# A change to a kernel

A Trainium2 kernel in raw Bass. Each change is traced through the code before it is run; then its result is given, and at the end why.

## The inputs

From the reference program:

~~~python
kernel_name = 'mk_adj_preln_d1_adj_r2_0ad647'
_drawn_inputs = setup_inputs
def setup_inputs(seed: int=0):
    np.random.seed(seed)
    _w = jnp.asarray
    def _rec_inputs():
        import jax
        import jax.numpy as jnp
        _gk = jax.random.key(seed)
        x = 7.22e-05 + 1 * jax.random.normal(jax.random.fold_in(_gk, 1), (64, 128, 1024), jnp.float32)
        _a = jax.random.bernoulli(jax.random.fold_in(_gk, 2), 0.0625, (128, 128))
        _a = jnp.logical_or(_a, jnp.swapaxes(_a, -1, -2))
        _a = jnp.logical_or(_a, jnp.eye(128, dtype=bool))
        _af = _a.astype(jnp.float32)
        _af = _af * jax.random.uniform(jax.random.fold_in(_gk, 3), (128, 128), jnp.float32, 0.05, 0.27663)
        adj = _af
        return (x, adj)
    x, adj = _rec_inputs()
    def _L0_gnn_setup():
        import jax, jax.numpy as jnp
        import numpy as np
        N, B, T = (1024, 16, 128)
        key = jax.random.key(seed)
        k1, k2, k3, k4 = jax.random.split(key, 4)
        x = jax.random.normal(k1, (B, T, N), dtype=jnp.float32)
        weight = jax.random.normal(k2, (T, T), dtype=jnp.float32) * (1.0 / np.sqrt(T))
        bias = jax.random.normal(k3, (T,), dtype=jnp.float32) * 0.01
        u = jax.random.uniform(k4, (N * N, 2), dtype=jnp.float32, minval=1e-06, maxval=1.0 - 1e-06)
        gumbel = -jnp.log(-jnp.log(u))
        return {'x': x, 'weight': weight, 'bias': bias, 'gumbel': gumbel}
    _L0_gnn_all = _L0_gnn_setup()
    _L0_gnn_in = {k: v for k, v in _L0_gnn_all.items() if k in ('bias', 'gumbel')}
    del _L0_gnn_all
    return {'x': x, 'adj': adj, 'L0_gnn_bias': _L0_gnn_in['bias'], 'L0_gnn_gumbel': _L0_gnn_in['gumbel']}
def setup_inputs(seed=0):
    import zlib
    import numpy as np
    out = dict(_drawn_inputs(seed))
    spreads = {}
    factors = {'L0_gnn_bias': 8.0, 'L0_gnn_gumbel': 12.466}
    for name, (base, spread) in spreads.items():
        noise = np.random.default_rng([zlib.crc32(name.encode()), seed]).standard_normal(out[name].shape)
        drawn = base * np.exp(spread * noise) if base else spread * noise
        out[name] = jnp.asarray(drawn.astype(out[name].dtype))
    for name, factor in factors.items():
        out[name] = (out[name] * factor).astype(out[name].dtype)
    return out
~~~

## The kernel

This version passes the check below. Parts that the changes do not touch are left out, as marked.

~~~python
from contextlib import ExitStack
import concourse.bass as bass
from concourse import mybir
FP32 = mybir.dt.float32
BF16 = mybir.dt.bfloat16
FP16 = mybir.dt.float16
# ... lines 7 to 13 stand in the diff
    HALF = 512
    QUARTER = 256
    PAIRS = B // 2
    EPS = 1e-5
    GROUP = 4
    ROUNDS = PAIRS // GROUP
    KEPT = 2 * ROUNDS
    XPAIRS = 8
    FOURS = XPAIRS // 2
    HPAIRS = 4
    LATE = 2
    QUADS = PAIRS // 2
    SPILLED = [0, 2] + list(range(GROUP, PAIRS - GROUP, GROUP))
    AHEAD = [1, 3]
    LATE_PAIRS = [PAIRS - 2, PAIRS - 1]
    ORDER = (LATE_PAIRS + AHEAD + SPILLED
# ... lines 30 to 37 left out
    HSLOTS = 3
    XSLOTS = 3
    RING = 3
    gum = gumbel.rearrange("(c p d) k -> c p (d k)", c=C, p=128)
    bias_col = bias.rearrange("(p a) -> p a", a=1)
    ctx = ExitStack()
    with ctx:
        def sb(name, shape, dt=FP32):
            return ctx.enter_context(nc.sbuf_tensor(name, shape, dt))
        def sem(name):
            return ctx.enter_context(nc.semaphore(name))
        ident = sb("ident", [128, 128])
        identb = sb("identb", [128, 128], BF16)
        identh = sb("identh", [128, 128], FP16)
        ones = sb("ones", [128, 128])
        w_sb = sb("w_sb", [128, T])
        bias_sb = sb("bias_sb", [128, 1])
# ... lines 55 to 60 left out
        node = sb("node", [128, 10, C])
        dmax = sb("dmax", [128, 4])
        main = sb("main", [128, 27136])
        bmem = sb("bmem", [128, 49 * HALF])
        def view(tile, at, size):
# ... lines 66 to 71 stand in the diff
        kept = view(bmem, 0, KEPT * N).rearrange("p (k n) -> p k n", k=KEPT)
        above = view(bmem, 0, C * N).rearrange("p (c n) -> p c n", c=C)
        graph = above
        adj = view(main, 4 * N, 4 * N).bitcast(BF16).rearrange("p (c n) -> p c n", c=C)
        nmask = view(main, 8 * N, 4 * N).bitcast(BF16).rearrange("p (c n) -> p c n", c=C)
        GSLOTS = 4
        gin = view(bmem, 16 * N + HALF, GSLOTS * 2 * N).rearrange("p (s n k) -> p s n k", s=GSLOTS, k=2)
        right = view(main, 12 * N, 2 * N).bitcast(FP16)
        KC = C // 2
        FROM = [max(i + 1, KC) for i in range(C)]
# ... lines 82 to 87 left out
        ring = view(main, 19 * N, RING * N).rearrange("p (s k n) -> p s k n", s=RING, k=4)
        u_keep = view(main, 22 * N, 7 * QUARTER)
        v_keep = view(main, 22 * N + 7 * QUARTER, 7 * QUARTER)
        first_two = view(main, 22 * N + 14 * QUARTER, HALF)
        both = view(main, 22 * N + 16 * QUARTER, QUARTER)
        spill = nc.dram_tensor("spill", [KEPT // 2, 128, 2 * N], FP32)
        ps = ctx.enter_context(nc.psum_tensor("ps", [128, 8, HALF], FP32))
        def bank(k, n=1):
            return ps[:, k:k + n, :].rearrange("p k n -> p (k n)")
# ... lines 97 to 114 left out
        def quarters(tile):
            return {(i, j): tile[:, i, QUARTER * j:QUARTER * (j + 1)] for i in range(2) for j in range(2)}
        def a_block(quad, i, j):
            return factor[:, quad % 2, 2 * i:2 * i + 2, HALF * j:HALF * (j + 1)]
# ... lines 119 to 124 stand in the diff
        def piece(slot, b):
            if b == 3:
                return ps[:, ZBANK, QUARTER * ON_Y[slot]:QUARTER * ON_Y[slot] + QUARTER]
            return ps[:, (YBANK if ON_Y[slot] else XBANK) + b, :]
        def done(quad, slot, b):
            return 28 * quad + 4 * slot + b + 1
        def result(quad, i, j):
            at = (2 * quad + i) % XSLOTS
            return xres[:, at, :, HALF * j:HALF * (j + 1)]
        def twice(piece_):
            return piece_.unsqueeze(1).to_broadcast([128, 2, QUARTER])
        small = bank(7)[:, 0:24].rearrange("p (k c b) -> p k c b", k=2, c=3)
        s_const = sem("s_const")
        s_in = sem("s_in")
        s_x = [sem(f"s_x{k}") for k in range(XPAIRS)]
        SINGLE = 3
        s_x_first = [sem(f"s_x_first{k}") for k in range(SINGLE)]
# ... lines 142 to 157 left out
        s_dve = sem("s_dve")
        s_sum = sem("s_sum")
        s_sq = sem("s_sq")
        s_col = sem("s_col")
# ... lines 162 to 171 left out
        s_tr = sem("s_tr")
        s_sym = sem("s_sym")
        s_nm = sem("s_nm")
# ... lines 175 to 180 stand in the diff
        s_csq = sem("s_csq")
        s_lsq = sem("s_lsq")
        s_mask = sem("s_mask")
# ... lines 184 to 189 left out
        s_inner = sem("s_inner")
        s_spill = [sem(f"s_spill{k}") for k in range(KEPT // 2)]
        s_back = sem("s_back")
        s_res = [sem(f"s_res{k}") for k in range(XSLOTS)]
# ... lines 194 to 199 left out
        s_prod = sem("s_prod")
        s_zero = sem("s_zero")
        s_ycopy = sem("s_ycopy")
        s_ukeep = sem("s_ukeep")
        s_vkeep = sem("s_vkeep")
        s_first2 = sem("s_first2")
        s_fin = sem("s_fin")
        s_g22 = sem("s_g22")
# ... lines 208 to 213 stand in the diff
            if not isinstance(value, int) or value > 0:
                eng.wait_ge(s, value)
        def rounds_to_last(eng, count, body):
# ... lines 217 to 224 left out
        def blk(j):
            return slice(128 * j, 128 * j + 128)
        def half(j):
            return slice(HALF * j, HALF * j + HALF)
        def squares(i, c0, c1):
            return bank((0, 2, 6, 4, 0, 2, 4, 0)[i], 2)[:, c0:c1]
        def first_col(i):
            return 0 if i < KC else 128 * i
        def turned(i):
            return ps[:, 6 + i % 2, :].bitcast(FP16)
        PSUM3 = (6, 2, 4)
        def chunks(quad):
            if quad + 1 not in WEIGHED:
                return ()
# ... lines 239 to 246 stand in the diff
                             ).then_inc(s_spill[g], 16)
            for p in range(PAIRS):
                if p >= XPAIRS:
                    sp.wait_ge(s_h, 2 * (p - XPAIRS) + 2)
# ... lines 251 to 256 stand in the diff
            def load_gumbel(i):
                sp.dma_start(gin[:, i % GSLOTS, :, :].rearrange("p n k -> p (n k)"), gum[i, :, :]
                             ).then_inc(s_g[i % GSLOTS], 16)
# ... lines 260 to 264 left out
            for i in range(GSLOTS, C):
                sp.wait_ge(s_above, i - GSLOTS + 1)
# ... lines 267 to 269 left out
            def load_h(j):
                if j >= HSLOTS:
                    sp.wait_ge(s_chunk, 2 * (j - HSLOTS) + 2)
                sp.dma_start(hbuf[:, j % HSLOTS, :], x[STREAM[j], :, :]).then_inc(s_hload[j % HSLOTS], 16)
            def load_res(i):
                if i >= XSLOTS:
                    sp.wait_ge(s_st[i % XSLOTS], 16 * (i // XSLOTS))
# ... lines 277 to 282 stand in the diff
                    sp.wait_ge(s_low, 16 * quad + 16)
                else:
                    sp.wait_ge(s_pool, 8 * quad + 8)
                sp.dma_start(out[2 * ORDER[i]:2 * ORDER[i] + 2, :, :].rearrange("b t n -> t b n"),
                             xres[:, i % XSLOTS, :, :]).then_inc(s_st[i % XSLOTS], 16)
            sp.wait_ge(s_sum, 2)
# ... lines 289 to 297 stand in the diff
                        g = 2 * (quad + 1 - LOADED[0]) + k
                        sp.wait_ge(s_spill[g], 16)
                        sp.dma_start(factor[:, (quad + 1) % 2, 2 * k:2 * k + 2, :].rearrange("p b n -> p (b n)"),
                                     spill[g, :, :]).then_inc(s_back, 16)
                if quad:
                    store(2 * quad - 2)
# ... lines 304 to 306 left out
                if quad:
                    store(2 * quad - 1)
                    load_res(2 * quad + 1)
                for m in range(3):
                    j = 4 * turn + 3 + m
                    if quad + 1 in WEIGHED and j < len(STREAM):
                        load_h(j)
# ... lines 314 to 322 stand in the diff
            pool.memset(eps_sb[:, :], EPS / 4).then_inc(s_const, 1)
            pool.memset(hsum[:, :], 0.0).then_inc(s_const, 1)
            pool.wait_ge(s_const, 3)
            pool.affine_select(out=ident[:, :], in_=ones[:, :], compare_op=ALU.is_equal, fill=0.0, base=0,
                               pattern=[[-1, 128]], channel_multiplier=1).then_inc(s_const, 1)
            pool.wait_ge(s_const, 4)
            pool.tensor_copy(identb[:, :], ident[:, :]).then_inc(s_const, 1)
            pool.tensor_copy(identh[:, :], ident[:, :]).then_inc(s_const, 1)
            def add_even(r):
                for k in range(XPAIRS):
                    pair = r * XPAIRS + k
                    pool.wait_ge(s_h, pair * 2 + 1)
                    wait(pool, s_even, pair)
                    pool.tensor_tensor(hsum[:, :], hsum[:, :], h1[:, k % HPAIRS, 0, :], ALU.add).then_inc(s_even, 1)
            rounds(pool, PAIRS // XPAIRS, add_even)
# ... lines 338 to 343 left out
            for i in range(1, C - 3):
                pool.wait_ge(s_edge, i + 1)
                if i > 1:
# ... lines 347 to 354 stand in the diff
            def finish_here(quad, j):
                y = result(quad, 0, j)
                n = 8 * quad + 4 * j
# ... lines 358 to 360 left out
                pool.tensor_tensor(both, first_two[:, 0:QUARTER], first_two[:, QUARTER:HALF], ALU.add
                                   ).then_inc(s_pool, 1)
                pool.wait_ge(s_fin, 8 * quad + 4 * j + 4)
                add(y[:, 0, 0:QUARTER], first_two[:, 0:QUARTER], n)
# ... lines 365 to 370 stand in the diff
        @block.scalar
        def _(act):
            act.wait_ge(s_const, 2)
            act.activation(dmax[:, 3:4], eps_sb[:, :], ACT.Sqrt)
            def std(g, turn, b0=0, b1=4):
# ... lines 376 to 386 stand in the diff
            def first(r):
                start = isinstance(r, int) and r == 0
                end = isinstance(r, int) and r > 0
                for g in range(FOURS):
                    four = r * FOURS + g
                    if g or not start:
                        relu((2 * g - 2) % XPAIRS, r * XPAIRS + 2 * g - 2, four - 1)
                    if end and g == FOURS - 1:
                        std(g, four, 0, 2)
                    else:
                        std(g, four)
                    if g or not start:
                        relu((2 * g - 1) % XPAIRS, r * XPAIRS + 2 * g - 1, four - 1)
# ... lines 400 to 405 left out
            def keep(g, b):
                n = g * 2 + b
                act.wait_ge(s_hw, n + 1)
# ... lines 409 to 416 stand in the diff
                act.activation(wide[:, half(f)], hsum[:, half(f)], ACT.Square, scale=1.0 / B).then_inc(s_sq, 1)
            def keep_late(n, first_bank):
                act.wait_ge(s_late_hw, n + 1)
                act.activation(factor[:, 0, n, :], bank(first_bank, 2), ACT.Copy).then_inc(s_late, 1)
            keep_late(0, 2)
            act.wait_ge(s_guard, 1)
            act.activation(node[:, 1, :], node[:, 0, :], ACT.Sqrt).then_inc(s_root, 1)
            keep_late(1, 4)
            keep_late(2, 0)
            def relu_of(j):
                at, n = j % HSLOTS, STREAM[j]
# ... lines 428 to 435 stand in the diff
                if i:
                    act.wait_ge(s_cnt, i)
                act.activation(hsum[:, :], nmask[:, i, :], ACT.Copy, accum_out=node[:, 6, i:i + 1]
# ... lines 439 to 441 left out
            def square_right(i):
                if i < C - 1:
                    act.wait_ge(s_right, i + 1)
                act.activation(squares(i, first_col(i), N), squares(i, first_col(i), N), ACT.Square).then_inc(s_csq, 1)
            def square_left(i, j0, j1):
                act.wait_ge(s_left, i - KC + 1)
                act.activation(squares(i, 128 * j0, 128 * j1), turned(i)[:, 128 * j0:128 * j1], ACT.Square
                               ).then_inc(s_lsq, 1)
            for i in range(C):
                act.wait_ge(s_com, i + 1)
                if i < C - 1:
                    act.activation(right[:, RIGHT[i]:RIGHT[i + 1]], squares(i, 128 * FROM[i], N), ACT.Copy
                                   ).then_inc(s_right, 1)
                if i == C - 1:
                    square_left(i, 0, KC)
                    square_left(i, KC, i)
# ... lines 458 to 463 stand in the diff
                if bias:
                    act.activation(to[:, 0:QUARTER], from_[:, 0:QUARTER], ACT.Identity, bias=bias_sb[:, :])
                    act.activation(to[:, QUARTER:HALF], from_[:, QUARTER:HALF], ACT.Copy).then_inc(s, 1)
                else:
                    act.activation(to, from_, ACT.Copy).then_inc(s, 1)
# ... lines 469 to 479 left out
            for f in range(2):
                act.wait_ge(s_rep, 3 + f)
                act.activation(columns[:, half(f)], ps[:, 1 + f, :], ACT.Copy).then_inc(s_repc, 1)
            weigh(0, AFTER)
            def copy_y(quad, b):
                act.wait_ge(s_prod, done(quad, 0, b))
# ... lines 486 to 492 left out
            def keep_first_two(quad, slot, before):
                act.wait_ge(s_prod, done(quad, slot, 0))
                if before > 0:
                    act.wait_ge(s_pool, before)
                source = piece(slot, 0)
                act.activation(first_two[:, 0:QUARTER], source[:, 0:QUARTER], ACT.Identity, bias=bias_sb[:, :]
                               ).then_inc(s_first2, 1)
                act.activation(first_two[:, QUARTER:HALF], source[:, QUARTER:HALF], ACT.Copy).then_inc(s_first2, 1)
            def keep_bank(quad, slot, b, to, before, s):
                act.wait_ge(s_prod, done(quad, slot, b))
                if b == 0 and before > 0:
                    act.wait_ge(s_low, before)
                width = QUARTER if b == 3 else HALF
                move(to[:, HALF * b:HALF * b + width], piece(slot, b), b == 0, s)
            for quad in range(QUADS):
# ... lines 508 to 513 left out
                for b in range(4):
                    keep_bank(quad, 2, b, u_keep, 16 * quad, s_ukeep)
                    weigh(quad, (2, b))
                for b in range(4):
                    keep_bank(quad, 3, b, v_keep, 16 * quad - 8, s_vkeep)
                    weigh(quad, (3, b))
                weigh(quad, (4, 1))
                weigh(quad, (5, 1))
                keep_first_two(quad, 5, 8 * quad + 4)
                weigh(quad, (6, 1))
# ... lines 524 to 530 stand in the diff
            def aggregate(g, b0=0, b1=4):
                for b in range(b0, b1):
                    last = dve.bn_aggr(mv[:, g % 2, b, :], stats[:, g % 2, b, :])
                last.then_inc(s_mv, 1)
            def invert(g, turn, b0=0, b1=4):
                half, _, _, inv, *_ = rows(g, b0, b1)
                dve.wait_ge(s_std, turn + 1)
                dve.reciprocal(inv, half).then_inc(s_inv, 1)
            def quotient(g, turn, b0=0, b1=4):
                _, quot, _, inv, _, var = rows(g, b0, b1)
# ... lines 541 to 552 left out
            def set_rstd(g, turn, b0=0, b1=4):
                dve.wait_ge(s_newton, turn + 1)
                _, _, std_, again, *_ = rows(g, b0, b1)
                dve.reciprocal(rstd[:, batches(turn, b0, b1)], std_).then_inc(s_rstd, 1)
                dve.reciprocal(again, std_).then_inc(s_rstd, 1)
            def set_shift(g, turn, b0=0, b1=4):
                _, _, _, again, mean, _ = rows(g, b0, b1)
                dve.wait_ge(s_rstd, turn * 2 + 2)
                dve.scalar_tensor_tensor(out=shift[:, batches(turn, b0, b1)], in0=mean, scalar=-1.0, in1=again,
                                         op0=ALU.mult, op1=ALU.mult).then_inc(s_row, 1)
            def whole_chain(g, turn, b0=0, b1=4):
                invert(g, turn, b0, b1)
                quotient(g, turn, b0, b1)
                newton(g, turn, b0, b1)
                set_rstd(g, turn, b0, b1)
                set_shift(g, turn, b0, b1)
            def first(r):
                start = isinstance(r, int) and r == 0
                end = isinstance(r, int) and r > 0
# ... lines 572 to 578 stand in the diff
                            dve.wait_ge(s_x[k] if b else s_x_first[k], 16)
                        elif f == b == 0:
                            dve.wait_ge(s_x[k], (r + 1) * 16)
                        return dve.bn_stats(stats[:, g % 2, c // 2, 6 * f:6 * f + 6], xin[:, k, b, half(f)])
                    if at_once:
                        dve.wait_ge(s_bn, four)
                        aggregate(g - 1)
                        long_step(0)
                        whole_chain(g - 1, four - 1)
                        for c in range(1, 7):
                            if end and g == FOURS - 1 and c == 4:
                                dve.wait_ge(s_bn, four + 1)
# ... lines 591 to 597 left out
                    else:
                        long_step(0)
                        if before:
                            dve.wait_ge(s_bn, four)
# ... lines 602 to 626 left out
            def step(ins):
                chain[0] += 1
                ins.then_inc(s_dve, 1)
                dve.wait_ge(s_dve, chain[0])
# ... lines 631 to 648 left out
            dve.wait_ge(s_even, PAIRS)
            for f in range(2):
                dve.wait_ge(s_last_half if f == 0 else s_odd, PAIRS if f else 1)
                dve.tensor_tensor(hsum[:, half(f)], ps[:, f, :], hsum[:, half(f)], ALU.add).then_inc(s_sum, 1)
# ... lines 653 to 655 left out
            dve.tensor_scalar(node[:, 0, :], ps[:, 6, 0:C], 1e-24, None, ALU.max).then_inc(s_guard, 1)
            inverse_root(1, 1.0 / B)
            diagonal()
            for f in range(2):
                dve.wait_ge(s_rep, f + 1)
                dve.tensor_tensor(hsum[:, half(f)], ps[:, 6 + f, :], hsum[:, half(f)], ALU.mult).then_inc(s_unit, 1)
# ... lines 662 to 669 left out
            def outer_sums(quad):
                a11, a21, a22 = (a_block(quad, i, j) for i, j in ((0, 0), (1, 0), (1, 1)))
                ready(quad, True, 0)
                dve.tensor_tensor(sum1, a21, a22, ALU.add).then_inc(s_outer, 1)
                dve.tensor_tensor(a21, a11, a21, ALU.subtract).then_inc(s_outer, 1)
                dve.wait_ge(s_outer, 4 * quad + 1)
                dve.tensor_tensor(sum2, sum1, a11, ALU.subtract).then_inc(s_outer, 1)
            def outer_last(quad):
                dve.wait_ge(s_prod, done(quad, 2, 3))
                dve.tensor_tensor(sum2, a_block(quad, 0, 1), sum2, ALU.subtract).then_inc(s_outer, 1)
# ... lines 680 to 688 stand in the diff
                    elif slot in (2, 4):
                        dve.wait_ge(s_outer, 4 * quad + 3)
                    elif slot == 5:
                        dve.wait_ge(s_outer, 4 * quad + 4)
                    dve.tensor_tensor(s1, q[1, 0], q[1, 1], ALU.add).then_inc(s_comb, 1)
                elif k == 1:
                    dve.tensor_tensor(s3, q[0, 0], q[1, 0], ALU.subtract).then_inc(s_comb, 1)
                elif k == 2:
                    dve.wait_ge(s_comb, 4 * n + 1)
                    dve.tensor_tensor(s2, s1, q[0, 0], ALU.subtract).then_inc(s_comb, 1)
                else:
                    dve.wait_ge(s_comb, 4 * n + 3)
                    dve.tensor_tensor(s4, q[0, 1], s2, ALU.subtract).then_inc(s_comb, 1)
            def inner_sums(quad, slot):
                for k in range(4):
                    inner_sum(quad, slot, k)
            for i in range(C):
                if i < GSLOTS:
                    dve.wait_ge(s_above, i + 1)
                else:
# ... lines 709 to 715 stand in the diff
                dve.tensor_tensor(nmask[:, i, :], ps[:, 4 + i % 2, :].bitcast(BF16), adj[:, i, :], ALU.max
# ... lines 717 to 725 stand in the diff
                    if i >= KC:
                        dve.wait_ge(s_lsq, i - KC + 1 + f)
                    if i < C - 1 or f:
                        dve.wait_ge(s_csq, i + 1)
                        diag = squares(i, 128 * i, 128 * i + 128)
                        own = adj[:, i, blk(i)]
                        dve.scalar_tensor_tensor(out=own, in0=diag, scalar=1.0, in1=own, op0=ALU.is_gt,
                                                 op1=ALU.mult).then_inc(s_mask, 1)
# ... lines 734 to 744 stand in the diff
            step(dve.tensor_tensor(node[:, 5, :], node[:, 5, :], node[:, 8, :], ALU.mult))
            dve.tensor_scalar(node[:, 9, :], node[:, 5, :], dmax[:, 2:3], None, ALU.mult).then_inc(s_rows, 1)
            diagonal()
            dve.wait_ge(s_bits, 1)
            dve.memset(piece(0, 3), 0.0).then_inc(s_zero, 1)
            dve.wait_ge(s_rows, 1)
            made = [0]
            def scaled(i, f):
                dve.scalar_tensor_tensor(out=graph[:, i, half(f)], in0=graph[:, i, half(f)],
                                         scalar=node[:, 9, i:i + 1], in1=columns[:, half(f)],
                                         op0=ALU.mult, op1=ALU.mult).then_inc(s_scaled, 1)
                made[0] += 1
            def minus(to, a, b, after):
                dve.wait_ge(s_scaled, after)
                dve.tensor_tensor(to, a, b, ALU.subtract).then_inc(s_scaled, 1)
                made[0] += 1
                return made[0]
            def inner_of(q):
# ... lines 763 to 765 left out
                one = minus(t1, b[0, 1], b[0, 0], made[0] if t1 is b[0, 1] else start)
                two = minus(t2, b[1, 1], t1, one)
                dve.wait_ge(s_scaled, two)
                dve.tensor_tensor(t4, b[1, 0], t2, ALU.subtract).then_inc(s_inner, 1)
# ... lines 770 to 804 left out
            def finish(quad, j):
# ... lines 806 to 808 left out
                dve.wait_ge(s_res[2 * quad % XSLOTS], 16 * (2 * quad // XSLOTS + 1))
                dve.wait_ge(s_prod, done(quad, slot, 3))
                dve.tensor_tensor(y[:, 1, 0:QUARTER], piece(slot, 3), y[:, 1, 0:QUARTER], ALU.add
                                  ).then_inc(s_fin, 1)
                if not j:
                    dve.wait_ge(s_fin, n + 1)
                    dve.memset(piece(slot, 3), 0.0).then_inc(s_zero, 1)
                dve.tensor_tensor(y[:, 0, :], piece(slot, 2), y[:, 0, :], ALU.add).then_inc(s_fin, 1)
                dve.wait_ge(s_fin, n + 2)
                five, seven = (piece(slot, 1)[:, QUARTER * c:QUARTER * (c + 1)] for c in range(2))
                dve.tensor_tensor(y[:, :, QUARTER:HALF], twice(five), y[:, :, QUARTER:HALF], ALU.add
                                  ).then_inc(s_fin, 1)
                dve.wait_ge(s_fin, n + 3)
                low = y[:, 1, :].rearrange("p (k n) -> p k n", k=2)
                dve.tensor_tensor(low, twice(seven), low, ALU.add).then_inc(s_fin, 1)
            def add_kept(quad, slot, to, copied, s):
                for b in range(4):
                    at = to[:, HALF * b:HALF * b + (QUARTER if b == 3 else HALF)]
# ... lines 827 to 836 stand in the diff
                dve.wait_ge(made, 4 * quad + 4)
                dve.wait_ge(s_res[(2 * quad + 1) % XSLOTS], 16 * ((2 * quad + 1) // XSLOTS + 1))
                add(ch[1], ch[0])
                add(y[:, 0, :], kept_[:, 4 * QUARTER:6 * QUARTER])
                dve.wait_ge(s_low, n + 1)
                add(ch[3], ch[1])
                add(y[:, 1, 0:QUARTER], ch[6])
                dve.wait_ge(s_low, n + 2)
                add(y[:, :, QUARTER:HALF], twice(ch[2]))
                add(y[:, 0, 0:QUARTER], ch[0])
# ... lines 847 to 882 stand in the diff
            pe.wait_ge(s_in, 32)
            def times_weight(h, first_bank):
                for c in range(C):
                    last = pe.matmul(ps[:, first_bank + c // 4, blk(c % 4)], h[:, blk(c)], w_sb[:, :],
                                     start=True, stop=True)
                return last
            def late_times_weight(n, first_bank):
                pair = PAIRS - LATE + n // 2
                times_weight(h1[:, pair % HPAIRS, n % 2, :], first_bank).then_inc(s_late_hw, 1)
            def first(r):
                start = isinstance(r, int) and r == 0
                end = isinstance(r, int) and r > 0
# ... lines 895 to 898 left out
                for k in range(XPAIRS):
                    pair = r * XPAIRS + k
                    pe.wait_ge(s_h, pair * 2 + 2)
                    for f in range(2):
                        last = pe.matmul(ps[:, f, :], ident[:, :], h1[:, k % HPAIRS, 1, half(f)],
                                         start=start and k == 0, stop=True, skip_group_check=True)
                        if end and k == XPAIRS - 1 and f == 0:
                            last.then_inc(s_last_half, 1)
                    last.then_inc(s_odd, 1)
# ... lines 908 to 921 left out
            def column_sums(b):
                for j in range(C):
                    if j % KC == 0:
                        pe.wait_ge(s_sq, j // KC + 1)
                    last = pe.matmul(ps[:, b, j:j + 1], wide[:, blk(j)], ones[:, 0:1], start=True, stop=True)
                last.then_inc(s_col, 1)
            def replicate(first_bank, before):
                for j in range(C):
                    pe.wait_ge(s_diag, before + j + 1)
                    last = pe.matmul(ps[:, first_bank + j // 4, blk(j % 4)], ones[:, :], wide[:, blk(j)],
                                     start=True, stop=True)
                    if j % 4 == 3:
                        last.then_inc(s_rep, 1)
# ... lines 935 to 938 left out
            for i in range(C):
# ... lines 940 to 943 left out
                for f in range(2):
                    if i == 0:
                        pe.wait_ge(s_unit, f + 1)
                    last = pe.matmul(ps[:, PSUM3[i % 3] + f, :], hsum[:, blk(i)], hsum[:, half(f)],
                                     start=True, stop=True)
                last.then_inc(s_dot, 1)
# ... lines 950 to 952 left out
            def transposes(i):
                if i >= 2:
                    pe.wait_ge(s_sym, i - 1)
                for j in range(C):
                    last = pe.transpose(ps[:, 4 + i % 2, :].bitcast(BF16)[:, blk(j)], adj[:, j, blk(i)], identb[:, :])
                last.then_inc(s_tr, 1)
            def common(i, k):
                for f in range(2):
                    cols = slice(max(first_col(i), HALF * f), HALF * (f + 1))
                    if cols.start < cols.stop:
                        last = pe.matmul(squares(i, cols.start, cols.stop), nmask[:, k, blk(i)], nmask[:, k, cols],
                                         start=k == 0, stop=k == C - 1)
                if k == C - 1:
                    last.then_inc(s_com, 1)
            def left(i):
                if i >= KC + 2:
                    pe.wait_ge(s_lsq, i - KC - 1)
# ... lines 970 to 972 left out
                for j in range(i):
                    at = RIGHT[j] + 128 * (i - FROM[j])
                    last = pe.transpose(turned(i)[:, blk(j)], right[:, at:at + 128], identh[:, :])
                last.then_inc(s_left, 1)
# ... lines 977 to 1003 left out
            for part, source in enumerate((graph[:, C - 3, :], graph[:, C - 2, :], wide[:, :], graph[:, C - 1, :])):
                if part < 2:
                    pe.wait_ge(s_edge, C - 2 + part)
                elif part == 2:
                    pe.wait_ge(s_colsum, C - 4)
# ... lines 1009 to 1017 stand in the diff
            def weigh(quad, at):
                for k, place in enumerate(chunks(quad)):
                    if place == at:
                        n = 8 * TURN[quad + 1] + k
# ... lines 1022 to 1025 left out
                        for c in range(KC):
                            last = pe.matmul(ps[:, WBANK, blk(c)], hbuf[:, j % HSLOTS, blk(KC * (k % 2) + c)],
                                             w_sb[:, :], start=True, stop=True)
                        last.then_inc(s_chunk, 1)
# ... lines 1030 to 1033 left out
            def free(quad, slot, b):
                if b == 3:
                    if slot == 0:
                        pe.wait_ge(s_zero, 2 * quad + 1)
                    elif slot == 1:
                        pe.wait_ge(s_ycopy, 4 * quad + 4)
                    elif slot == 2:
                        pe.wait_ge(s_zero, 2 * quad + 2)
                    elif slot == 3:
                        pe.wait_ge(s_ukeep, 4 * quad + 4)
                    elif slot == 4:
                        pe.wait_ge(s_vkeep, 4 * quad + 4)
                    elif slot == 5:
                        pe.wait_ge(s_g22, 4 * quad + 4)
                    elif slot == 6:
                        pe.wait_ge(s_fin, 8 * quad + 5)
                elif slot == 0:
                    if quad:
                        pe.wait_ge(s_g21, 4 * quad - 4 + b + 1)
                elif slot in (1, 2):
                    pe.wait_ge(s_ycopy, 4 * quad + b + 1)
                elif slot == 3:
                    pe.wait_ge(s_ukeep, 4 * quad + b + 1)
# ... lines 1057 to 1062 left out
                    pe.wait_ge(s_vkeep, 4 * quad + b + 1)
                elif slot == 6:
                    pe.wait_ge(s_g22, 4 * quad + b + 1)
            for quad in range(QUADS):
# ... lines 1067 to 1073 stand in the diff
                    if quad == 0:
                        pe.wait_ge(s_inner, slot + 1)
                    for b, parts in enumerate((((q[0, 0], moving[0, 0]), (s2, t2)),
                                               ((s1, t1), (s3, t3)),
                                               ((q[0, 1], moving[1, 0]), (s4, moving[1, 1])),
                                               ((q[1, 1], t4),))):
                        free(quad, slot, b)
                        for e, (left_, right_) in enumerate(parts):
                            for c in range(2):
                                last = pe.matmul(piece(slot, b)[:, QUARTER * e:QUARTER * (e + 1)], left_[:, blk(c)],
                                                 right_[:, c, :], start=slot in FRESH and b < 3 and e == c == 0,
                                                 stop=c == 1, skip_group_check=True)
                        last.then_inc(s_prod, 1)
# ... lines 1087 to 1104 left out
~~~

## The check

Each version is built for the chip and then run in the instruction-level simulator with its race detector on. The run must end, and the outputs must be finite and agree with the reference within bounds. A version can fail by a data race, a semaphore race, a deadlock, NaN or inf, wrong values, a read of memory that it has not written, or a refusal by the build. The simulator fills memory that was never written with NaN and refuses most reads of bytes that still belong to an earlier tile.

## Change 1, to the kernel above

~~~diff
--- before.py
+++ after.py
@@ -7,7 +7,6 @@
 ALU = mybir.AluOpType
 ACT = mybir.ActivationFunctionType
 AX_X = mybir.AxisListType.X
-RMAX = bass.bass_isa.ReduceOp.max
 def gnn_kernel(nc, x, weight, bias, gumbel, out):
     B, T, N = x.shape
     C = N // 128
@@ -66,6 +65,8 @@
             return tile[:, at:at + size]
         xin = view(main, 0, XPAIRS * 2 * N).rearrange("p (s b n) -> p s b n", s=XPAIRS, b=2)
         h1 = view(main, 16 * N, HPAIRS * 2 * N).rearrange("p (s b n) -> p s b n", s=HPAIRS, b=2)
+        dmax_diag = view(main, 26 * N + QUARTER, 128)
+        early = view(main, 12 * N, 2 * N).rearrange("p (s k n) -> p s k n", s=2, k=4)
         hsum = view(main, 24 * N, N)
         wide = view(main, 25 * N, N)
         columns = hsum
@@ -119,6 +120,11 @@
         def stationary(quad, slot):
             return quarters((a_block(quad, 0, 0), a_block(quad, 0, 1), sum2, sum1, a_block(quad, 1, 0), sum2,
                              a_block(quad, 1, 1))[slot])
+        EARLY = (3, 4)
+        def sums_of(quad, slot):
+            n = 7 * quad + slot
+            home = early[:, EARLY.index(n)] if n in EARLY else ring[:, n % RING]
+            return tuple(home[:, k, :] for k in range(4))
         XBANK, YBANK, ZBANK, WBANK = 0, 3, 6, 7
         ON_Y = (False, False, True, True, False, True, False)
         FRESH = (0, 4)
@@ -175,6 +181,8 @@
         s_cnt = sem("s_cnt")
         s_pmax = sem("s_pmax")
         s_gmax = sem("s_gmax")
+        s_every = sem("s_every")
+        s_maxed = sem("s_maxed")
         s_com = sem("s_com")
         s_right = sem("s_right")
         s_left = sem("s_left")
@@ -208,6 +216,7 @@
         s_g21 = sem("s_g21")
         s_pool = sem("s_pool")
         s_low = sem("s_low")
+        s_end = sem("s_end")
         s_st = [sem(f"s_st{k}") for k in range(XSLOTS)]
         block = ctx.enter_context(nc.Block())
         def wait(eng, s, value):
@@ -239,8 +248,6 @@
             return CHUNKS if quad else FIRST_CHUNKS
         @block.sync
         def _(sp):
-            sp.dma_start(w_sb[:, :], weight).then_inc(s_in, 16)
-            sp.dma_start(bias_sb[:, :], bias_col).then_inc(s_in, 16)
             def spill_group(g):
                 sp.wait_ge(s_kept, 2 * g + 2)
                 sp.dma_start(spill[g, :, :], kept[:, 2 * g:2 * g + 2, :].rearrange("p k n -> p (k n)")
@@ -251,6 +258,9 @@
                 if p < SINGLE:
                     sp.dma_start(xin[:, p, 0, :], x[2 * p, :, :]).then_inc(s_x_first[p], 16)
                     sp.dma_start(xin[:, p, 1, :], x[2 * p + 1, :, :]).then_inc(s_x[p], 16)
+                    if p == SINGLE - 1:
+                        sp.dma_start(w_sb[:, :], weight).then_inc(s_in, 16)
+                        sp.dma_start(bias_sb[:, :], bias_col).then_inc(s_in, 16)
                 else:
                     sp.dma_start(xin[:, p % XPAIRS, :, :], x[2 * p:2 * p + 2, :, :].rearrange("b t n -> t b n")
                                  ).then_inc(s_x[p % XPAIRS], 16)
@@ -277,6 +287,17 @@
                 sp.dma_start(xres[:, i % XSLOTS, :, :],
                              x[2 * ORDER[i]:2 * ORDER[i] + 2, :, :].rearrange("b t n -> t b n")
                              ).then_inc(s_res[i % XSLOTS], 16)
+            def columns_of(tile, b0, b1, j):
+                return tile[b0:b1, :, half(j)].rearrange("b t n -> t b n")
+            def store_last():
+                i, quad = PAIRS - 1, QUADS - 1
+                to = out[2 * ORDER[i]:2 * ORDER[i] + 2, :, :]
+                sp.wait_ge(s_low, 16 * quad + 16)
+                sp.dma_start(columns_of(to, 0, 2, 1), result(quad, 1, 1)).then_inc(s_st[i % XSLOTS], 16)
+                sp.wait_ge(s_end, 6)
+                sp.dma_start(columns_of(to, 0, 1, 0), result(quad, 1, 0)[:, 0:1, :]).then_inc(s_st[i % XSLOTS], 16)
+                sp.wait_ge(s_end, 8)
+                sp.dma_start(columns_of(to, 1, 2, 0), result(quad, 1, 0)[:, 1:2, :]).then_inc(s_st[i % XSLOTS], 16)
             def store(i):
                 quad = i // 2
                 if i % 2:
@@ -289,9 +310,11 @@
             for j in range(HSLOTS):
                 load_h(j)
             sp.wait_ge(s_bits, 1)
-            for i in range(XSLOTS):
-                load_res(i)
+            load_res(0)
+            load_res(1)
             for quad in range(QUADS):
+                if quad == 1:
+                    load_res(2)
                 if quad + 1 in LOADED:
                     sp.wait_ge(s_prod, 28 * quad)
                     for k in range(2):
@@ -314,9 +337,9 @@
                     if m == 0 and quad and quad + 1 < QUADS:
                         load_res(2 * quad + 2)
             store(PAIRS - 2)
-            store(PAIRS - 1)
+            store_last()
             for k in range(XSLOTS):
-                sp.wait_ge(s_st[k], 16 * len(range(k, PAIRS, XSLOTS)))
+                sp.wait_ge(s_st[k], 16 * (len(range(k, PAIRS, XSLOTS)) + (2 if k == (PAIRS - 1) % XSLOTS else 0)))
         @block.gpsimd
         def _(pool):
             pool.memset(ones[:, :], 1.0).then_inc(s_const, 1)
@@ -347,8 +370,6 @@
                     pool.wait_ge(s_colsum, i - 1)
                 pool.tensor_tensor(wide[:, :], graph[:, 0, :] if i == 1 else wide[:, :], graph[:, i, :], ALU.add
                                    ).then_inc(s_colsum, 1)
-            pool.wait_ge(s_pmax, 1)
-            pool.partition_all_reduce(dmax[:, 1:2], dmax[:, 0:1], 128, RMAX).then_inc(s_gmax, 1)
             def add(out_, in_, count):
                 pool.tensor_tensor(out_, out_, in_, ALU.add).then_inc(s_pool, 1)
                 return count + 1
@@ -365,6 +386,7 @@
                 pool.wait_ge(s_pool, n + 1)
                 add(y[:, 0, QUARTER:HALF], both, n)
                 add(y[:, 1, :].rearrange("p (k n) -> p k n", k=2), twice(both), n)
+            pool.wait_ge(s_inner, 7)
             for quad in range(QUADS):
                 finish_here(quad, 0)
                 finish_here(quad, 1)
@@ -376,11 +398,11 @@
                 act.wait_ge(s_mv, turn + 1)
                 act.activation(half_std[:, g % 2, b0:b1], mv[:, g % 2, b0:b1, 1], ACT.Sqrt, bias=eps_sb[:, :],
                                scale=0.25).then_inc(s_std, 1)
-            def relu(k, pair, four):
+            def relu(k, pair, four, both_of=(0, 1)):
                 act.wait_ge(s_row, four + 1)
                 wait(act, s_even, pair - HPAIRS + 1)
                 wait(act, s_odd, pair - HPAIRS + 1)
-                for b in range(2):
+                for b in both_of:
                     n = pair * 2 + b
                     act.activation(h1[:, k % HPAIRS, b, :], xin[:, k % XPAIRS, b, :], ACT.Relu,
                                    bias=shift[:, bass.ds(n, 1)], scale=rstd[:, bass.ds(n, 1)]).then_inc(s_h, 1)
@@ -409,8 +431,9 @@
                 act.activation(kept[:, bass.ds(n, 1), :], bank(2 + 2 * b, 2).rearrange("p (a n) -> p a n", a=1),
                                ACT.Copy).then_inc(s_kept, 1)
             rounds_to_last(act, PAIRS // XPAIRS, first)
-            relu(XPAIRS - 2, PAIRS - 2, PAIRS // 2 - 1)
+            relu(XPAIRS - 2, PAIRS - 2, PAIRS // 2 - 1, (0,))
             std(FOURS - 1, PAIRS // 2, 2, 4)
+            relu(XPAIRS - 2, PAIRS - 2, PAIRS // 2 - 1, (1,))
             relu(XPAIRS - 1, PAIRS - 1, PAIRS // 2)
             for f in range(2):
                 act.wait_ge(s_sum, f + 1)
@@ -428,8 +451,6 @@
                 act.wait_ge(s_hload[at], 16 * (j // HSLOTS + 1))
                 act.activation(hbuf[:, at, :], hbuf[:, at, :], ACT.Relu, bias=shift[:, n:n + 1],
                                scale=rstd[:, n:n + 1]).then_inc(s_relu, 1)
-            relu_of(0)
-            relu_of(1)
             keep_late(3, 0)
             def count(i):
                 act.wait_ge(s_nm, i + 1)
@@ -458,6 +479,8 @@
                 elif i >= KC:
                     square_left(i, 0, i)
                 square_right(i)
+            relu_of(0)
+            relu_of(1)
             act.wait_ge(s_guard, 2)
             act.activation(node[:, 1, :], node[:, 0, :], ACT.Sqrt).then_inc(s_root, 1)
             def move(to, from_, bias, s):
@@ -524,7 +547,6 @@
         @block.vector
         def _(dve):
             dve.wait_ge(s_const, 5)
-            dve.wait_ge(s_in, 32)
             def rows(g, b0, b1):
                 return (half_std[:, g % 2, b0:b1], *(small[:, g % 2, c, b0:b1] for c in range(3)),
                         mv[:, g % 2, b0:b1, 0], mv[:, g % 2, b0:b1, 1])
@@ -572,7 +594,7 @@
                 for g in range(FOURS):
                     four = r * FOURS + g
                     before = g >= 1 or not start
-                    at_once = start and g == 1 or end and g >= 2
+                    at_once = start and g == 1 or end and g == FOURS - 1
                     def long_step(c):
                         k, b, f = 2 * g + c // 4, c // 2 % 2, c % 2
                         if f == 0 and start and k < SINGLE:
@@ -680,9 +702,9 @@
             def inner_sum(quad, slot, k):
                 n = 7 * quad + slot
                 q = stationary(quad, slot)
-                s1, s2, s3, s4 = (ring[:, n % RING, e, :] for e in range(4))
+                s1, s2, s3, s4 = sums_of(quad, slot)
                 if k == 0:
-                    if n >= RING:
+                    if n >= RING and n not in EARLY:
                         dve.wait_ge(s_prod, 4 * (n - RING) + 4)
                     if slot < 2:
                         ready(quad, False, slot)
@@ -709,7 +731,6 @@
                     dve.wait_ge(s_above2, i - GSLOTS + 1)
                 dve.wait_ge(s_dot, i + 1)
                 dve.tensor_tensor(adj[:, i, :], bank(PSUM3[i % 3], 2), above[:, i, :], ALU.is_gt).then_inc(s_adj, 1)
-                inner_sum(0, i // 4, i % 4)
             dve.wait_ge(s_late_hw, 2 * LATE)
             for i in range(C):
                 dve.wait_ge(s_tr, i + 1)
@@ -717,9 +738,12 @@
                                   ).then_inc(s_sym, 1)
                 dve.wait_ge(s_sym, i + 1)
                 dve.tensor_tensor(nmask[:, i, blk(i)], nmask[:, i, blk(i)], identb[:, :], ALU.max).then_inc(s_nm, 1)
+                inner_sum(0, i // 4, i % 4)
             outer_sums(0)
             dve.wait_ge(s_cnt, C)
             dve.reduce_max(dmax[:, 0:1], node[:, 6, :], AX_X).then_inc(s_pmax, 1)
+            dve.wait_ge(s_pmax, 1)
+            dve.tensor_scalar(dmax_diag[:, :], ident[:, :], dmax[:, 0:1], None, ALU.mult).then_inc(s_gmax, 1)
             for i in range(C):
                 for f in range(1 if i < C - 1 else 2):
                     cols = slice(0, N) if i < C - 1 else half(f)
@@ -734,11 +758,17 @@
                         dve.wait_ge(s_mask, i + 1)
                     dve.tensor_tensor(graph[:, i, cols], squares(i, cols.start, cols.stop), adj[:, i, cols], ALU.mult
                                       ).then_inc(s_edge, 1)
+            dve.wait_ge(s_every, 1)
+            dve.reduce_max(dmax[:, 1:2], ps[:, ZBANK, 0:128], AX_X).then_inc(s_maxed, 1)
+            dve.wait_ge(s_maxed, 1)
+            step(dve.reciprocal(dmax[:, 2:3], dmax[:, 1:2]))
             inner_sums(0, 2)
-            dve.wait_ge(s_gmax, 1)
-            step(dve.reciprocal(dmax[:, 2:3], dmax[:, 1:2]))
+            dve.wait_ge(s_left, KC)
+            inner_sums(0, 3)
+            inner_sums(0, 4)
             dve.wait_ge(s_col, 2)
-            step(dve.tensor_scalar(node[:, 7, :], ps[:, 2, 0:C], dmax[:, 2:3], None, ALU.mult))
+            degrees = bank(2, 2).rearrange("p (c n) -> p c n", c=C)
+            step(dve.tensor_scalar(node[:, 7, :], degrees[:, :, 0], dmax[:, 2:3], None, ALU.mult))
             dve.tensor_scalar(node[:, 0, :], node[:, 7, :], 1e-6, None, ALU.max).then_inc(s_guard, 1)
             step(dve.tensor_scalar(node[:, 8, :], node[:, 7, :], 0.0, None, ALU.is_gt))
             inverse_root(2, 1.0)
@@ -827,10 +857,9 @@
                     dve.wait_ge(copied, 4 * quad + b + 1)
                     dve.wait_ge(s_prod, done(quad, slot, b))
                     dve.tensor_tensor(at, piece(slot, b), at, ALU.add).then_inc(s, 1)
-            def finish_kept(quad, j, kept_, made):
+            def finish_kept(quad, j, kept_, made, n):
                 y = result(quad, 1, j)
                 low = y[:, 1, :].rearrange("p (k n) -> p k n", k=2)
-                n = 16 * quad + (0 if j else 8)
                 ch = [kept_[:, QUARTER * c:QUARTER * (c + 1)] for c in range(7)]
                 def add(out_, in_):
                     dve.tensor_tensor(out_, out_, in_, ALU.add).then_inc(s_low, 1)
@@ -847,36 +876,65 @@
                 dve.wait_ge(s_low, n + 5)
                 add(y[:, 0, QUARTER:HALF], ch[1])
                 add(low, twice(ch[3]))
+            def finish_last():
+                quad = QUADS - 1
+                y = result(quad, 1, 0)
+                one, six, five, seven = (piece(6, c // 2)[:, QUARTER * (c % 2):QUARTER * (c % 2 + 1)] for c in range(4))
+                low = y[:, 1, :].rearrange("p (k n) -> p k n", k=2)
+                def add(out_, in_):
+                    dve.tensor_tensor(out_, in_, out_, ALU.add).then_inc(s_end, 1)
+                dve.wait_ge(s_low, 16 * quad + 8)
+                dve.wait_ge(s_prod, done(quad, 6, 0))
+                add(y[:, 0, :].rearrange("p (k n) -> p k n", k=2), twice(one))
+                add(low, twice(one))
+                dve.wait_ge(s_end, 1)
+                add(y[:, 0, QUARTER:HALF], six)
+                dve.wait_ge(s_end, 2)
+                add(low, twice(six))
+                dve.wait_ge(s_prod, done(quad, 6, 1))
+                dve.wait_ge(s_end, 4)
+                add(y[:, :, QUARTER:HALF], twice(five))
+                dve.wait_ge(s_prod, done(quad, 6, 2))
+                dve.wait_ge(s_end, 5)
+                add(y[:, 0, :], piece(6, 2))
+                add(low, twice(seven))
+                dve.wait_ge(s_prod, done(quad, 6, 3))
+                dve.wait_ge(s_end, 7)
+                add(y[:, 1, 0:QUARTER], piece(6, 3))
             for quad in range(QUADS):
                 if quad:
                     outer_sums(quad)
                     inner_sums(quad, 2)
-                    finish_kept(quad - 1, 0, u_keep, s_g21)
+                    finish_kept(quad - 1, 0, u_keep, s_g21, 16 * quad - 8)
                 else:
                     prepare(3)
-                inner_sums(quad, 3)
+                if quad:
+                    inner_sums(quad, 3)
                 finish(quad, 0)
                 if quad == 0:
                     prepare(4)
-                inner_sums(quad, 4)
-                if quad == 0:
+                if quad:
+                    inner_sums(quad, 4)
+                else:
                     prepare(5)
                 outer_last(quad)
                 inner_sums(quad, 5)
                 if quad == 0:
                     prepare(6)
                 inner_sums(quad, 6)
+                if quad == QUADS - 1:
+                    finish_kept(quad, 0, u_keep, s_ukeep, 16 * quad)
                 add_kept(quad, 4, v_keep, s_vkeep, s_g22)
                 if quad + 1 < QUADS:
                     inner_sums(quad + 1, 0)
-                finish_kept(quad, 1, v_keep, s_g22)
+                finish_kept(quad, 1, v_keep, s_g22, 16 * quad + (0 if quad + 1 < QUADS else 8))
                 finish(quad, 1)
-                add_kept(quad, 6, u_keep, s_ukeep, s_g21)
-                dve.wait_ge(s_g21, 4 * quad + 4)
-                dve.memset(piece(6, 3), 0.0).then_inc(s_zero, 1)
                 if quad + 1 < QUADS:
+                    add_kept(quad, 6, u_keep, s_ukeep, s_g21)
+                    dve.wait_ge(s_g21, 4 * quad + 4)
+                    dve.memset(piece(6, 3), 0.0).then_inc(s_zero, 1)
                     inner_sums(quad + 1, 1)
-            finish_kept(QUADS - 1, 0, u_keep, s_g21)
+            finish_last()
         @block.tensor
         def _(pe):
             pe.wait_ge(s_const, 6)
@@ -1009,9 +1067,13 @@
                 for j in range(C):
                     if part == 3:
                         pe.wait_ge(s_edge, C + j // KC)
-                    last = pe.matmul(ps[:, 2, j:j + 1], source[:, blk(j)], ones[:, 0:1], start=part == j == 0,
-                                     stop=True, skip_group_check=True)
+                    last = pe.matmul(ps[:, 2 + j // KC, blk(j % KC)], source[:, blk(j)], ones[:, :],
+                                     start=part == j % KC == 0, stop=True, skip_group_check=True)
+                if part == 1:
+                    pe.wait_ge(s_gmax, 1)
+                    pe.matmul(ps[:, ZBANK, 0:128], ones[:, :], dmax_diag[:, :], start=True, stop=True).then_inc(s_every, 1)
             last.then_inc(s_col, 1)
+            pe.wait_ge(s_maxed, 1)
             for b in range(YBANK, WBANK):
                 last = pe.matmul(ps[:, b, :], identb[:, :], nmask[:, 0, half(0)], start=True, stop=True)
             last.then_inc(s_bits, 1)
@@ -1067,7 +1129,7 @@
                 for slot in range(7):
                     n = 7 * quad + slot
                     q = stationary(quad, slot)
-                    s1, s2, s3, s4 = (ring[:, n % RING, k, :] for k in range(4))
+                    s1, s2, s3, s4 = sums_of(quad, slot)
                     moving = MOVING[slot]
                     t1, t2, t3, t4 = inner[slot]
                     pe.wait_ge(s_comb, 4 * n + 4)
~~~

### Trace

1. Hunks in order.
- RMAX is removed.
- `dmax_diag` goes at main 26N+256, 128 wide. `early` goes at main 12N, 2N wide.
- `sums_of` sends n = 3, 4 to `early`, the rest to `ring`.
- New semaphores `s_every`, `s_maxed`, `s_end`.
- SP: the weight and bias loads move behind the first three pairs, `store_last` is added, `load_res(2)` moves to quad 1, and the final `s_st` count changes.
- Pool: `partition_all_reduce` is removed and `wait_ge(s_inner, 7)` is added.
- Act: `relu` is split by batch; `relu_of(0)` and `relu_of(1)` move behind the squares.
- DVE: the `s_in` wait is removed, `at_once` changes, and the inner sums of slots 0 and 1 move to the transpose loop. The max goes through a diagonal and PSUM bank 6. Slots 3 and 4 are summed early, degrees are read from `bank(2, 2)`, and the tail gets `finish_last`.
- PE: column sums are 128 wide in banks 2 and 3, a matmul goes into ZBANK, and `s_maxed` is waited for before the bits matmuls.

2. Space. `main` has 27136 columns. `both` ends at 26N+256 = 26880, and `dmax_diag` occupies 26880 to 27008. It fits and touches neither `both` nor `wide` (25N to 26N). `early` is 2·4·256 = 2048 columns, exactly 12N to 14N, the same bytes as `right`.

3. Does `early` overwrite `right` while it is read? `right` is read by the transposes in `left(i)` for i = 4..7, each ending in `then_inc(s_left, 1)`. DVE runs `dve.wait_ge(s_left, KC)`, value 4, before `inner_sums(0, 3)`. The fourth increment is on the last transpose of i = 7, and the Trainium skill page on TensorE says matmuls complete in program order. Closed.

4. Ring reuse. n = 5 uses slot 2 and waits for s_prod 12, past the readers of n = 2. n = 6 uses slot 0 and waits for 16, past n = 0. n = 7 uses slot 1 and waits for 20. The waits are at least strong enough. Slots 3 and 4 of quad 0 need `sum1` and `a21`; `inner_sums(0, 2)` has already waited for s_outer 3. `s_comb` still counts n in order 0..6. PE uses the same `sums_of`.

5. `load_res(2)` in quad 1: does it land on `early`? The place of `xres` is left out, and so are the FIRST_CHUNKS that set the preceding `s_chunk` waits. This stays open and no finding rests on it.

6. Pool's `wait_ge(s_inner, 7)`: can it hang? The seventh increment is in DVE's `prepare(6)`, judging from PE's `s_inner, slot + 1`. Before it DVE runs `finish(0, 0)`, which in the printed lines waits for `s_res`, `s_prod` and `s_fin`, then `outer_last`, needing s_prod 12. Those products need `s_ycopy`, `s_zero` and `s_inner`, none from Pool. The first printed Act wait with a positive Pool count is `keep_first_two(quad, 5, 8 * quad + 4)`, behind slot 5's product. No cycle is visible.

7. The global max. DVE waits for s_cnt 8, reduces into `dmax[:, 0:1]`, waits for s_pmax 1, and writes `ident * dmax` with s_gmax. PE waits for s_gmax 1 and multiplies ones by the diagonal, so each output row holds all 128 maxima. The `reduce_max` of `ps[:, 6, 0:128]` gives the maximum on every partition. DVE reaches s_gmax before its edge loop, so PE's wait after part 1 does not close a cycle.

8. Is bank 6 free then? Its late users are `turned(4)` and `turned(6)`. PE has waited for s_edge 7, which is graph block 6; DVE reached that only after s_lsq 3, the square of `turned(6)`. Free. The bits matmuls overwrite bank 6, and `pe.wait_ge(s_maxed, 1)` holds them behind the `reduce_max` read. Closed for bank 6.

9. Column sums. `part == j % KC == 0` is a chained comparison, true for part 0 with j = 0 and j = 4. Bank 2 takes j = 0..3 and bank 3 takes j = 4..7. Each bank is opened once by a start matmul that clears its bits; the other blocks then overwrite and later parts add. `squares(5, ...)` sat in banks 2 and 3, and part 0 waits for s_edge 6, after graph block 5 was made. The sums are correct when written.

10. Who keeps bank 3 until it is read? The reader is `degrees = bank(2, 2)...`, then `dve.tensor_scalar(node[:, 7, :], degrees[:, :, 0], ...)` after `dve.wait_ge(s_col, 2)`. It reads column 0 of eight blocks: four in bank 2, four in bank 3.

11. PE after the sums: `last.then_inc(s_col, 1)`, `pe.wait_ge(s_maxed, 1)`, then `for b in range(YBANK, WBANK)`. With YBANK = 3 and WBANK = 7, b takes 3, 4, 5, 6. The first trip writes all 512 columns of `ps[:, 3, :]` with `start=True`. That includes columns 0, 128, 256 and 384 of bank 3, the degrees of j = 4..7.

12. Does `s_maxed` order that write behind the degree read? It is incremented by the `reduce_max` of bank 6. After it DVE runs a reciprocal, `inner_sums(0, 2)`, the `s_left` wait, `inner_sums(0, 3)`, `inner_sums(0, 4)`, the `s_col` wait, and only then the read. So `s_maxed` precedes the read. The `s_col` increment precedes both the read and the PE write, and orders neither against the other. No other wait stands between `s_col` and the bits loop. Before the change the sums were in `ps[:, 2, j:j + 1]`, bank 2 alone, which the bits loop never touches.

13. Schedule. PE part 3 needs s_edge 9, the last edge, and then four matmuls. DVE has twelve inner sums to run after the max. PE will probably write bank 3 before DVE reads it, so half of the degrees would also be 0/1 mask values. The unordered write and read exist on every schedule.

14. The tail. On the last quad `finish_kept(quad, 0, ...)` starts at s_low 16q, where the previous quad's call ended. The v_keep call starts at 16q+8 and ends at 16q+16, the value `store_last` waits for. `finish_last` makes 8 increments: the sixth is the last write of y[:, 0, :], the eighth the last of y[:, 1, :], matching waits 6 and 8. The final s_st count adds 2 to slot 31 % 3 = 1, matching three DMAs instead of one.

15. Act and loads. `relu_of` only moves later and its `s_relu` consumers are in the weighting. The batch split keeps increment order n = 60, then 61. PE keeps `pe.wait_ge(s_in, 32)`; the bias is used by Act far later.

16. Weighing. The fault met first is the bank 3 conflict between PE's bits matmul and DVE's degree read, certain by the printed lines. The wrong degrees are its consequence. The forecast is a data race reported by the detector.

Verdict before the run: it fails with a data race (chance of passing: 4 in 100).

### Result

The version failed with a data race.

~~~text
PsumBankConflict: PSUM bank conflict (core 0): DVE READ(ps) and the earlier PE WRITE(ps) both use PSUM bank 3, partitions 0-31, and nothing orders them: the earlier instruction is PE instruction #472 and engine DVE is only synchronized with PE instructions through #471.
Prior Instruction I-5503 :  PE Matmult wait:S[s_maxed]>=1 out=[dt.float32@ps_set+1536:[[4096, 128], [1, 512]]] in=[dt.bfloat16@main_set+16384:[[54272, 128], [1, 512]], dt.bfloat16@identb_set:[[128, 128], [1, 128]]] start_tensor_calc=True stop_tensor_calc=True tile_size=(128, 128) tile_position=(0, 0) 
Current Instruction I-2718 : DVE TensorScalarPtr wait:S[s_col]>=2 out=[dt.float32@node_set+56:[[80, 128], [1, 8]]] in=[dt.float32@ps_set+1024:[[4096, 128], [128, 8]], dt.float32@dmax_set+2:[[4, 128], [1, 1]]] op0=AluOpType.mult reverse0=False op1=AluOpType.bypass reverse1=False apply_transpose=False is_tensor_scalar_addr=False is_scalar_tensor_tensor=False is_tensor_tensor_scan=False negate_second_output=False  update:S[s_dve]++1
~~~

## Trying a fix

Steps 11 and 12 found this. PE instruction #472 is the b = 3 bits matmul, held only by s_maxed; the DVE TensorScalarPtr waiting for s_col is the degrees read. PE needs a wait issued after that read: s_guard 2 follows it on DVE, and also follows s_maxed.

~~~diff
--- before.py
+++ after.py
@@ -1074,5 +1074,5 @@
                     pe.matmul(ps[:, ZBANK, 0:128], ones[:, :], dmax_diag[:, :], start=True, stop=True).then_inc(s_every, 1)
             last.then_inc(s_col, 1)
-            pe.wait_ge(s_maxed, 1)
+            pe.wait_ge(s_guard, 2)
             for b in range(YBANK, WBANK):
                 last = pe.matmul(ps[:, b, :], identb[:, :], nmask[:, 0, half(0)], start=True, stop=True)
~~~

The degrees read passes through step before DVE raises s_guard to 2, so both banks 3 and 6 are read before the bits matmuls. DVE reaches that point on s_col and s_left, both raised earlier by PE, so no cycle closes. The wide sums stay. The remaining risk is step 5: load_res(2) may reach bytes of early before slots 3 and 4 of quad 0 are multiplied, and xres is not printed. Chance of passing: 77 in 100.

The patched version failed with a data race.

~~~text
RaceCondition: Single-core race (core 0)
READ(main) without proper synchronization with prior op WRITE(main) that updates s_res2 to 16, but this READ only waited on s_res2 >= 0. The prior op is SDMA packets on HWDGE queue of SP (qSPDynamicHW) engines 0,1,2,3,4,5,6,7,8,9,10,11,12,13,14,15 (#61 on engine 0).
Prior Instruction I-154 :  SP DMACopy out=[dt.float32@main_set+12288:[[27136, 128], [1024, 2], [1, 1024]]] in=[dt.float32@in_x_set+262144:[[1024, 128], [131072, 2], [1, 1024]]] queue=qSPDynamicHW mode=Copy oob_is_err=True cce_op=AluOpType.bypass single_packet=False ant_dge_precooked=True  update:S[s_res2]+=16
[cut]
~~~

### A second try, on top of the first

The bank 3 conflict is gone, and a fault that it hid now shows. I-154 is load_res(2): its source offset 262144 is batch 2, pair 1, and it writes main from 12288 = 12N for 2N columns, exactly early. The change put the sums of n = 3, 4 there and moved load_res(2) to quad 1, with no wait for their readers. The READ's instruction is cut. DVE's own reads of early precede s_guard 2 and s_bits, so it is likely PE's product of slot 3 or 4. An s_chunk wait of quad 0 does not prove those products done. SP needs a wait that follows the last reader, slot 4's b = 2 product with s4; slot 4's b = 3 product follows it: done(0, 4, 3) = 16 + 3 + 1 = 20. Slots 0 and 1 of xres end at 12N.

~~~diff
--- before.py
+++ after.py
@@ -315,4 +315,5 @@
             for quad in range(QUADS):
                 if quad == 1:
+                    sp.wait_ge(s_prod, done(0, 4, 3))
                     load_res(2)
                 if quad + 1 in LOADED:
~~~

PE products finish in order, so s_prod 20 puts every read of early before the load's write. In the printed lines the way to 20 needs s_res 0 and the h loads of quad 0, all issued earlier by SP, and the first DVE wait on s_res 2 is in quad 1, so no cycle is visible. The left-out weighing places and a further hidden fault in the new tail remain as risks. Chance of passing: 85 in 100.

The patched version passed the check.

The run confirms that both orders suffice; the `s_guard` wait alone left the second fault, and the patched version was not run on a chip. The faults are cured: `done(0, 4, 3)` counts the product that follows the last one that reads `early`. That the READ in the second message is one of PE's products is inferred, since its instruction is cut; the pass agrees with it. The `s_guard` wait also holds the bits matmuls of banks 4 to 6 behind the degree read, though they hold no degrees. That an `s_chunk` wait proves nothing for those products rests on left-out weighing places.

## Why change 1 failed

The first fault is decided by a rule that the message states: two engines' accesses to one PSUM bank in the same 32 partitions must be ordered. A common predecessor is not enough. The old loop was harmless because the sums lay in bank 2 alone, which the bits matmuls do not write.

The second fault follows from sharing bytes between `early` and slot 2 of `xres`. A load into a shared buffer must be ordered behind every reader of what the buffer holds. That the data has been written, or that SP has reached the next quad, proves nothing about PE's reads. Before the change the sums of n = 3, 4 lay in `ring`, so `load_res(2)` could follow `s_bits` directly.

A chip would be harmed by the first fault (not run). The Trainium skill's PSUM page says that an overlap raises `PSUM_COLLISION`. If PE finishes first, the degrees of j = 4..7 are mask values.

The trace in hindsight. Steps 10 to 12 decided the first fault, and they hold.

Step 5 left open whether `load_res(2)` lands on `early`, because the place of `xres` is left out. The second message settles it: the load covers exactly those columns. Step 3 checked only the older readers of those bytes, the transposes from `right`, and the new readers needed the same question towards the next writer. The patched version adds that wait for PE's products of quad 0.

Step 6 placed the seventh `s_inner` increment by PE's wait, and step 15 spoke of `s_relu` consumers; both rest on left-out lines. The patched version ran to its end, so Pool's wait did not hang.

To carry over. When a result moves to another bank or buffer, list every later writer of those bytes, loads included (for a PSUM bank, every later access of another engine to that bank in the same 32 partitions), and check that each is ordered behind every reader, for instance by a wait for the reader itself or for a compute instruction that follows it on its engine, as `s_guard` 2 follows the degree read. A semaphore raised by an earlier read of a different bank, such as `s_maxed`, does not order it, and neither does a later place in another engine's program.
